# A change to a kernel

A Trainium2 kernel in Tile for eight cores. Each change is traced through the code before it is run; then its result is given, and at the end why.

## The inputs

From the reference program:

~~~python
kernel_name = 'mk_macaron_d1_jaxref_r8_ceed17'
~~~

The reference program's inputs, by name, type and shape, before any split over the cores:

~~~text
L0_attn_x: bfloat16 [4, 1024, 128]
L0_attn_Wqkv_w: bfloat16 [384, 128]
L0_attn_Wqkv_b: bfloat16 [384]
L0_attn_gn_w: bfloat16 [128]
L0_attn_gn_b: bfloat16 [128]
L0_attn_out_w: bfloat16 [128, 128]
L0_attn_out_b: bfloat16 [128]
L0_ffn_router_w: bfloat16 [16, 128]
L0_ffn_bias: bfloat16 [16]
L0_ffn_gate_w: bfloat16 [16, 128, 128]
L0_ffn_up_w: bfloat16 [16, 128, 128]
L0_ffn_down_w: bfloat16 [16, 128, 128]
L0_ffn_sh_gate_w: bfloat16 [128, 256]
L0_ffn_sh_up_w: bfloat16 [128, 256]
L0_ffn_sh_down_w: bfloat16 [256, 128]
~~~

## The kernel

This version passes the check below.

~~~python
import concourse.bass as bass
import concourse.tile as tile
from concourse import mybir
from concourse.libnrt import PhysicalAddress, get_dma_mask_from_physical, logical_to_physical_core_id
BF = mybir.dt.bfloat16
F16 = mybir.dt.float16
F32 = mybir.dt.float32
ALU = mybir.AluOpType
ACT = mybir.ActivationFunctionType
AX = mybir.AxisListType
POOL = mybir.EngineType.Pool
P = 128
NC = 4
T = 1024.0
DELTA = 0.25
GROUPS = [list(range(8))]
class Plan:
    def __init__(self, act_u, pool_g, pool_w, pe_w, pool_q, pairs, order):
        self.act_u, self.pool_g, self.pool_w, self.pe_w = act_u, pool_g, pool_w, pe_w
        self.pool_q, self.pairs = pool_q, pairs
        self.order = order.split()
        self.last_act = [t for t in self.order if t[0] in "sc" and t[1:].isdigit()][-1]
        self.u_banks = ("u0", "u1", "u2") if pe_w else ("u0", "u1", "u2", "m")
        self.first = {j: i for i, j in pairs.items()}
        dma = [i for i in range(2, 18) if i not in pe_w]
        self.expert = {i: e for e, i in enumerate([*pe_w, *dma])}
PLANS = (
    Plan({0, 2, 4, 7, 10, 12, 13, 15, 16, 17}, {0, 2, 4, 13}, {10, 7, 5, 15}, [4], [7, 8, 11, 15],
         {},
         "h1 r1 u0 r2 r3 s1 h0 r4 r5 u1 r6 u2 s0 r7 h3 g1 c0 h2 r8 s3 u4 g0 r9 u3 r10 s2 d1 r11 h5 g3 e1 c2 h4 r12 c4 "
         "d0 g2 u6 r13 u5 s4 u7 s5 e0 r14 h6 g4 r15 c7 r16 h7 g5 ct s6 u10 cts s7 u8 g6 h8 q7 c10 b4 g7 h9 q8 s8 u13 "
         "w4 u9 s9 q11 g8 h10 c13 d4 q15 h11 g9 u11 s10 u16 w2 s11 e4 h12 w7 g10 u12 c16 w3 h13 g11 s12 d2 d3 e2 w5 e3 "
         "s13 d7 w6 h14 w8 u14 c12 w11 h15 s14 g13 d6 w9 u15 g12 d5 s15 d11 h16 g14 c15 d8 h17 w10 x13 d9 s16 e11 g15 "
         "u17 x12 s17 d13 e8 g16 e6 w15 d12 c17 w14 d10 e9 e5 w16 e10 d14 e14 g17 e7 d16 y13 e16 d15 x17 e15 y12 e13 "
         "d17 y17 e12 e17 "),
    Plan({0, 2, 4, 7, 10, 12, 13, 15, 16, 17}, {0, 2, 4, 13}, {10, 7, 5, 15}, [4], [7, 8, 11, 15],
         {},
         "h1 r1 u0 r2 r3 s1 h0 r4 r5 u1 r6 u2 s0 r7 h3 g1 c0 h2 r8 s3 u4 g0 r9 u3 r10 s2 d1 r11 h5 g3 e1 c2 h4 r12 c4 "
         "d0 g2 u6 r13 u5 s4 u7 s5 e0 r14 h6 g4 r15 c7 r16 h7 g5 ct s6 u10 cts s7 u8 g6 h8 q7 c10 b4 g7 h9 q8 s8 u13 "
         "w4 u9 s9 q11 g8 h10 c13 d4 q15 h11 g9 u11 s10 u16 w2 s11 e4 h12 w7 g10 u12 c16 w3 h13 g11 s12 d2 d3 e2 w5 e3 "
         "s13 d7 w6 h14 w8 u14 c12 w11 h15 s14 g13 d6 w9 u15 g12 d5 s15 d11 h16 g14 c15 d8 h17 w10 x13 d9 s16 e11 g15 "
         "u17 x12 s17 d13 e8 g16 e6 w15 d12 c17 w14 d10 e9 e5 w16 e10 d14 e14 g17 e7 d16 y13 e16 d15 x17 e15 y12 e13 "
         "d17 y17 e12 e17 "),
)
def input_shard_spec():
    return {"L0_attn_x": (("core_a", "core_b"), "hbm", None)}
def route_to(arm, rank):
    phys = logical_to_physical_core_id(arm.logical - arm.logical % 8 + rank, arm.node_id_4, trn_type="TRN2")
    pa = PhysicalAddress.from_phys(phys, node_id=arm.node_id_4)
    mask = get_dma_mask_from_physical(int(arm) % 128, phys)
    return dict(pid=pa.pnc, routing_id=pa.rid, dma_engine_mask=mask), bin(mask).count("1")
def kernel(tc, ins, outs):
    nc = tc.nc
    out = outs[0]
    v = nc.vector
    MANUAL = {mybir.EngineType.PE, mybir.EngineType.Activation, mybir.EngineType.DVE, POOL}
    with (
        tc.manual_schedule(engines=MANUAL),
        tc.sbuf_pool(name="const", bufs=1) as cp,
        tc.sbuf_pool(name="work", bufs=2) as wp,
        tc.psum_pool(name="ps", bufs=2) as pp,
    ):
        xb = cp.tile([P, NC, P], BF, name="xb")
        rw = cp.tile([16, P], BF, name="rw")
        biasb = cp.tile([P, 16], BF, name="biasb")
        sg = cp.tile([P, 256], BF, name="sg")
        su = cp.tile([P, 256], BF, name="su")
        gw = cp.tile([P, 16, P], BF, name="gw")
        uw = cp.tile([P, 16, P], BF, name="uw")
        dw = cp.tile([P, 16, P], BF, name="dw")
        sd = cp.tile([P, 2, P], BF, name="sd")
        wqkv = cp.tile([P, 3, P], BF, name="wqkv")
        wo = cp.tile([P, P], BF, name="wo")
        bqkv = cp.tile([1, 384], BF, name="bqkv")
        gnw_c = cp.tile([P, 1], BF, name="gnw_c")
        gnb_c = cp.tile([P, 1], BF, name="gnb_c")
        bo = cp.tile([1, P], BF, name="bo")
        def gate_up(q):
            s = slice(4 * q, 4 * q + 4)
            nc.sync.dma_start(out=gw[:, s], in_=ins["L0_ffn_gate_w"][s].rearrange("e d f -> d e f"))
            nc.sync.dma_start(out=uw[:, s], in_=ins["L0_ffn_up_w"][s].rearrange("e d f -> d e f"))
        def down_w(q):
            s = slice(8 * q, 8 * q + 8)
            nc.sync.dma_start(out=dw[:, s], in_=ins["L0_ffn_down_w"][s].rearrange("e f d -> f e d"))
        nc.sync.dma_start(out=xb[:], in_=ins["L0_attn_x"][:].rearrange("b (p c) d -> p (b c) d", p=P))
        nc.sync.dma_start(out=rw[:], in_=ins["L0_ffn_router_w"][:, :])
        nc.sync.dma_start(out=sg[:], in_=ins["L0_ffn_sh_gate_w"][:, :])
        nc.sync.dma_start(out=su[:], in_=ins["L0_ffn_sh_up_w"][:, :])
        gate_up(0)
        nc.sync.dma_start(out=sd[:], in_=ins["L0_ffn_sh_down_w"][:].rearrange("(k f) d -> f k d", k=2))
        gate_up(1)
        gate_up(2)
        down_w(0)
        gate_up(3)
        down_w(1)
        def late_loads():
            nc.sync.dma_start(out=wqkv[:], in_=ins["L0_attn_Wqkv_w"][:].rearrange("(k o) d -> o k d", k=3))
        def small_loads():
            dma = nc.gpsimd.dma_start
            dma(out=biasb[:], in_=ins["L0_ffn_bias"][:].partition_broadcast(P))
            dma(out=bqkv[:], in_=ins["L0_attn_Wqkv_b"][:].rearrange("(o n) -> o n", o=1))
            dma(out=wo[:], in_=ins["L0_attn_out_w"][:, :])
            dma(out=gnw_c[:], in_=ins["L0_attn_gn_w"][:].rearrange("(p o) -> p o", o=1))
            dma(out=gnb_c[:], in_=ins["L0_attn_gn_b"][:].rearrange("(p o) -> p o", o=1))
            dma(out=bo[:], in_=ins["L0_attn_out_b"][:].rearrange("(o n) -> o n", o=1))
        dummy = cp.tile([P, 1], F32, name="dummy")
        onesf = cp.tile([P, P], F32, name="onesf")
        v.memset(onesf[:], 1.0)
        eps_ln = cp.tile([P, 1], F32, name="eps_ln")
        v.memset(eps_ln[:], 1e-5)
        eps_g = cp.tile([P, 1], F32, name="eps_g")
        v.memset(eps_g[:], 1e-5 / (T * T))
        nc.scalar.activation(dummy[:], eps_ln[:], ACT.Sqrt)
        identh = cp.tile([P, P], F16, name="identh")
        identb = cp.tile([P, P], BF, name="identb")
        tmpf = cp.tile([P, P], F32, name="tmpf")
        nc.gpsimd.affine_select(out=tmpf[:], in_=onesf[:], pattern=[[-1, P]], compare_op=ALU.is_equal,
                                fill=0.0, base=0, channel_multiplier=1)
        ones1 = cp.tile([1, P], F16, name="ones1")
        v.memset(ones1[:], 1.0)
        dinv = cp.tile([1, P], BF, name="dinv")
        v.memset(dinv[:], 1.0 / (128.0 * DELTA))
        negavg = cp.tile([P, P], BF, name="negavg")
        v.memset(negavg[:], -1.0 / 128.0)
        thr = cp.tile([P, NC, 4, 4], F32, name="thr")
        v.memset(thr[:], 1e-37)
        for g in range(1, 4):
            v.memset(thr[:, :, g, 0:g], 0.0)
        v.tensor_copy(identb[:], tmpf[:])
        v.tensor_copy(identh[:], tmpf[:])
        small_loads()
        biash = cp.tile([P, 16], F32, name="biash")
        nc.gpsimd.tensor_scalar(out=biash[:], in0=biasb[:], scalar1=0.5, scalar2=None, op0=ALU.add)
        neg1 = cp.tile([P, NC, 16], F32, name="neg1")
        for e in range(16):
            nc.gpsimd.memset(neg1[:, :, e:e + 1], -1.0 - e * 2.0 ** -23)
        xn2 = wp.tile([P, NC, P + 2], F16, name="xn2")
        nc.gpsimd.memset(xn2[:, :, P:P + 2], 1.0)
        bm0 = cp.tile([P, P], F32, name="bm0")
        nc.gpsimd.affine_select(out=bm0[:].rearrange("p (a b) -> p a b", b=4), in_=onesf[:].rearrange("p (a b) -> p a b", b=4),
                                pattern=[[-4, 32], [0, 4]], compare_op=ALU.is_ge, fill=0.0, base=0, channel_multiplier=1)
        bm = cp.tile([P, P], F32, name="bm")
        nc.gpsimd.affine_select(out=bm[:].rearrange("p (a b) -> p a b", b=4), in_=bm0[:].rearrange("p (a b) -> p a b", b=4),
                                pattern=[[4, 32], [0, 4]], compare_op=ALU.is_ge, fill=0.0, base=3, channel_multiplier=-1)
        res = [pp.tile([P, 2, P], F32, tag=f"res{k}", bufs=1, name=f"res{k}") for k in range(2)]
        def rc(c):
            return res[c // 2][:, c % 2, :]
        def resmm(c, lhsT, rhs):
            nc.tensor.matmul(rc(c), lhsT=lhsT, rhs=rhs, start=False, stop=True, skip_group_check=True)
        def pst(shape, dt, tag, name):
            return pp.tile(shape, dt, tag=tag, bufs=1, name=name)
        def layer_norm(src, by_pool=(), norm_src=None, dst=None, delta=0.0, on_act=(), hooks={}):
            norm_src = norm_src or src
            st = wp.tile([P, NC, 6], F32, name="st")
            mv = wp.tile([P, NC, 2], F32, name="mv")
            sd_, rstd, mn, nb = (wp.tile([P, NC], F32, name=n) for n in ("sd_", "rstd", "mn", "nb"))
            def hook(n):
                if n in hooks:
                    hooks[n]()
            def stats(c):
                v.bn_stats(out=st[:, c], in_=src(c))
            def aggr(c):
                v.bn_aggr(out=mv[:, c], in_=st[:, c])
            def root(k):
                h = slice(2 * k, 2 * k + 2)
                nc.scalar.activation(sd_[:, h], mv[:, h, 1], ACT.Sqrt, bias=eps_ln[:])
            def inverse(k):
                h = slice(2 * k, 2 * k + 2)
                v.reciprocal(rstd[:, h], sd_[:, h])
                if delta:
                    v.scalar_tensor_tensor(out=mn[:, h], in0=sd_[:, h], scalar=-delta, in1=mv[:, h, 0], op0=ALU.mult, op1=ALU.add)
                if 2 * k in on_act:
                    v.scalar_tensor_tensor(out=nb[:, h], in0=mn[:, h], scalar=-1.0, in1=rstd[:, h], op0=ALU.mult, op1=ALU.mult)
            def norm(c):
                one = slice(c, c + 1)
                if c in on_act:
                    nc.scalar.activation(dst[:, c, 0:P], norm_src(c), ACT.Identity, bias=nb[:, one], scale=rstd[:, one])
                    return
                mean = mn[:, one] if delta else mv[:, c, 0:1]
                eng = nc.gpsimd if c in by_pool else v
                eng.tensor_scalar(out=dst[:, c, 0:P], in0=norm_src(c), scalar1=mean, scalar2=rstd[:, one],
                                  op0=ALU.subtract, op1=ALU.mult)
            stats(0)
            stats(1)
            aggr(0)
            hook("s1")
            stats(2)
            aggr(1)
            root(0)
            stats(3)
            hook("s3")
            aggr(2)
            aggr(3)
            inverse(0)
            root(1)
            norm(0)
            hook("r1")
            norm(1)
            inverse(1)
            hook("i1")
            norm(2)
            norm(3)
            return rstd, sd_
        def preload(func, after):
            nc.scalar.activation(dummy[:], after, func, scale=0.0, bias=eps_ln[:])
        def transpose_half(k, src, dst, dt, ident, tag, copy):
            t = pst([P, 256], dt, tag, "tk")
            for c in range(2):
                nc.tensor.transpose(t[:, c * P:(c + 1) * P], src[:, 2 * k + c, 0:P], ident[:])
            copy(dst[:, 256 * k:256 * k + 256], t[:])
        def logits(xT):
            lg = pst([P, NC, 16], F32, "m", "lg")
            for c in range(NC):
                for rhs, first in ((rwT, True), (rwc, False)):
                    nc.tensor.matmul(lg[:, c, :], lhsT=xT[:, c * P:(c + 1) * P], rhs=rhs[:], start=first, stop=not first)
            return lg
        def scaled_tanh(lg, rstd):
            ls = wp.tile([P, NC, 16], F32, name="ls")
            v.tensor_tensor(out=ls[:], in0=lg[:], in1=rstd[:].unsqueeze(2).to_broadcast([P, NC, 16]), op=ALU.mult)
            th = wp.tile([P, NC, 16], F32, name="th")
            nc.scalar.activation(th[:], ls[:], ACT.Tanh, scale=0.5)
            return th
        def warm(n, tag, src=None, lhsT=None):
            for _ in range(n):
                t = pst([P, 512], F32, tag, "warm")
                rhs = identh[:].unsqueeze(1).to_broadcast([P, NC, P]) if src is None else src
                nc.tensor.matmul(t[:], lhsT=identh[:] if lhsT is None else lhsT, rhs=rhs, start=True, stop=True)
        xc = lambda c: xb[:, c, :]
        xT1 = wp.tile([P, 512], BF, name="xT1")
        rwT = cp.tile([P, 16], BF, name="rwT")
        rwc = cp.tile([P, 16], F16, name="rwc")
        xn1 = wp.tile([P, NC, P], F16, name="xn1")
        xnT1 = wp.tile([P, 512], F16, name="xnT")
        lg = {}
        warm(2, "u2")
        transpose_half(0, xb, xT1, BF, identb, "u0", nc.scalar.copy)
        tp = pst([P, 16], BF, "h0", "tp")
        nc.tensor.transpose(tp[:], rw[:], identb[0:16, 0:16])
        nc.scalar.copy(rwT[:], tp[:])
        def ln1_s3():
            transpose_half(1, xb, xT1, BF, identb, "u1", nc.scalar.copy)
            warm(1, "u2")
            cp_ = pst([P, 16], F32, "h1", "cp_")
            nc.tensor.matmul(cp_[:], lhsT=negavg[:], rhs=rwT[:], start=True, stop=True)
            nc.scalar.copy(rwc[:], cp_[:])
            warm(1, "u2")
            lg[1] = logits(xT1)
            for k in range(2):
                nc.tensor.matmul(res[k][:], lhsT=identb[:], rhs=xb[:, 2 * k:2 * k + 2, :], start=True, stop=True,
                                 skip_group_check=True)
        def silu_table(after):
            nc.scalar.activation(dummy[:], after[:, 0:1], ACT.Silu)
        rstd1, sd1 = layer_norm(xc, (), None, xn1, hooks={"s3": ln1_s3})
        silu_table(sd1[:, 2:3])
        th1 = scaled_tanh(lg[1], rstd1)
        for k in range(2):
            transpose_half(k, xn1, xnT1, F16, identh, ("u2", "h1")[k], v.tensor_copy)
        warm(1, "u1")
        sdh = cp.tile([P, 2, P], BF, name="sdh")
        def scale_sd():
            v.tensor_scalar(out=sdh[:], in0=sd[:], scalar1=0.5, scalar2=None, op0=ALU.mult)
        def route(th, result):
            s = wp.tile([P, NC, 16], F32, name="s")
            v.scalar_tensor_tensor(out=s[:], in0=th[:], scalar=0.5, in1=biash[:].unsqueeze(1).to_broadcast([P, NC, 16]),
                                   op0=ALU.mult, op1=ALU.add)
            sc = wp.tile([P, NC, 16], F32, name="sc")
            nc.gpsimd.tensor_scalar(out=sc[:], in0=th[:], scalar1=1.0, scalar2=0.5, op0=ALU.add, op1=ALU.mult)
            mk = wp.tile([P, NC, 16], F32, name="mk")
            nc.gpsimd.tensor_copy(mk[:], neg1[:])
            sv = s[:].rearrange("p c (g h l) -> p (c g) h l", g=4, h=2)
            yield
            mx = wp.tile([P, 16, 2], F32, name="mx")
            v.tensor_tensor(out=mx[:], in0=sv[:, :, :, 0], in1=sv[:, :, :, 1], op=ALU.max)
            yield
            sm = wp.tile([P, 16, 2], F32, name="sm")
            v.tensor_tensor(out=sm[:], in0=sv[:, :, :, 0], in1=sv[:, :, :, 1], op=ALU.add)
            yield
            cr = wp.tile([P, 16], F32, name="cr")
            v.tensor_tensor(out=cr[:], in0=mx[:, :, 0], in1=mx[:, :, 1], op=ALU.add)
            yield
            tm = wp.tile([P, 16], F32, name="tm")
            v.tensor_tensor(out=tm[:], in0=sm[:, :, 0], in1=sm[:, :, 1], op=ALU.max)
            yield
            gs = wp.tile([P, NC, 4], F32, name="gs")
            v.tensor_tensor(out=gs[:].rearrange("p c g -> p (c g)"), in0=tm[:], in1=cr[:], op=ALU.max)
            yield
            D = wp.tile([P, NC, 4, 4], F32, name="D")
            v.tensor_tensor(out=D[:], in0=gs[:].unsqueeze(2).to_broadcast([P, NC, 4, 4]),
                            in1=gs[:].unsqueeze(3).to_broadcast([P, NC, 4, 4]), op=ALU.subtract)
            yield
            B = wp.tile([P, NC, 4, 4], F32, name="B")
            v.tensor_tensor(out=B[:], in0=D[:], in1=thr[:], op=ALU.is_ge)
            yield
            rk = wp.tile([P, 16], F32, name="rk")
            v.tensor_reduce(out=rk[:], in_=B[:].rearrange("p c g h -> p (c g) h"), axis=AX.X, op=ALU.add)
            yield
            gm = wp.tile([P, 16], mybir.dt.int32, name="gm")
            v.tensor_scalar(out=gm[:], in0=rk[:], scalar1=1.5, scalar2=None, op0=ALU.is_lt)
            yield
            v.copy_predicated(mk[:].rearrange("p c (g l) -> p (c g) l", g=4), gm[:].unsqueeze(2).to_broadcast([P, 16, 4]),
                              s[:].rearrange("p c (g l) -> p (c g) l", g=4))
            yield
            t8 = wp.tile([P, NC, 8], F32, name="t8")
            for c in range(NC):
                v.max(out=t8[:, c], in_=mk[:, c])
            yield
            wu = wp.tile([P, NC, 16], F32, name="wu")
            ws = wp.tile([P, NC], F32, name="ws")
            for c in range(NC):
                v.scalar_tensor_tensor(out=wu[:, c], in0=mk[:, c], scalar=t8[:, c, 3:4], in1=sc[:, c], op0=ALU.is_ge, op1=ALU.mult,
                                       accum_out=ws[:, c:c + 1])
            yield
            ws2 = wp.tile([P, NC], F32, name="ws2")
            v.tensor_scalar(out=ws2[:], in0=ws[:], scalar1=1e-20, scalar2=None, op0=ALU.add)
            yield
            rs = wp.tile([P, NC], F32, name="rs")
            v.reciprocal(rs[:], ws2[:])
            yield
            cw = wp.tile([P, NC, 16], F16, name="cw")
            v.scalar_tensor_tensor(out=cw[:], in0=wu[:], scalar=1.25, in1=rs[:].unsqueeze(2).to_broadcast([P, NC, 16]),
                                   op0=ALU.mult, op1=ALU.mult)
            result["cw"] = cw
            yield
        def ffn(xnT, th, plan, after_s=None, after_r=None, loads=None):
            h, u, sl, uc, g, w, bc = ({} for _ in range(7))
            q0 = len(plan.pe_w)
            wB = wp.tile([P, 16, 512], F16, name="wB", bufs=1)
            gate = [sg[:, i * P:(i + 1) * P] for i in range(2)] + [gw[:, plan.expert[i], :] for i in range(2, 18)]
            up = [su[:, i * P:(i + 1) * P] for i in range(2)] + [uw[:, plan.expert[i], :] for i in range(2, 18)]
            down = [sdh[:, i, :] for i in range(2)] + [dw[:, plan.expert[i], :] for i in range(2, 18)]
            result = {}
            steps = route(th, result)
            npair = max(1, *(len(p.pairs) for p in PLANS))
            def slot(tiles, i, name, bufs):
                if i not in tiles:
                    head = plan.first.get(i, i)
                    if head in plan.pairs:
                        t = wp.tile([P, 2, 512], F16, name=name + "2", bufs=npair)
                        tiles[head, "pair"] = t
                        tiles[head], tiles[plan.pairs[head]] = t[:, 0, :], t[:, 1, :]
                    else:
                        t = wp.tile([P, 512], F16, name=name, bufs=bufs)
                        tiles[head] = t[:]
                return tiles[i]
            def broadcast(tile, i):
                e = plan.expert[i]
                for c in range(NC):
                    nc.tensor.transpose(tile[:, c * P:(c + 1) * P], result["cw"][:, c, e:e + 1].to_broadcast([P, P]), identh[:])
            def spread(queue, i):
                e = plan.expert[i]
                queue.dma_start(out=wB[:, e - q0, :], in_=cts[e:e + 1, :].unsqueeze(1).to_broadcast([1, P, 512]))
            ct = cts = None
            for task in plan.order:
                kind = task if task in ("ct", "cts") else task[0]
                i = -1 if kind == task else int(task[1:])
                if kind == "r":
                    next(steps)
                    if i == 7 and after_r:
                        after_r()
                elif kind == "ct":
                    ct = pp.tile([16, 512], F16, tag="m", bufs=1, name="ct")
                    for c in range(NC):
                        nc.tensor.transpose(ct[:, c * P:(c + 1) * P], result["cw"][:, c, :], identh[:])
                elif kind == "cts":
                    cts = wp.tile([16, 512], F16, name="cts")
                    v.tensor_copy(cts[:], ct[:])
                    for j in range(2, 18):
                        if j not in plan.pe_w and j not in plan.pool_q:
                            spread(nc.sync, j)
                    if loads:
                        loads()
                elif kind == "q":
                    spread(nc.gpsimd, i)
                elif kind == "h":
                    h[i] = pp.tile([P, 512], F32, tag=f"h{i % 2}", bufs=1, name=f"h{i}")
                    nc.tensor.matmul(h[i][:], lhsT=gate[i], rhs=xnT[:], start=True, stop=True)
                elif kind == "u":
                    u[i] = pp.tile([P, 512], F32, tag=plan.u_banks[i % len(plan.u_banks)], bufs=1, name=f"u{i}")
                    nc.tensor.matmul(u[i][:], lhsT=up[i], rhs=xnT[:], start=True, stop=True)
                elif kind == "b":
                    bc[i] = pp.tile([P, 512], F16, tag="m", bufs=1, name=f"b{i}")
                    broadcast(bc[i], i)
                elif kind == "B":
                    bc[i] = pp.tile([P, 2, 512], F16, tag="m", bufs=1, name=f"b{i}")
                    broadcast(bc[i][:, 0, :], i)
                    broadcast(bc[i][:, 1, :], plan.pairs[i])
                elif kind == "s":
                    sl[i] = wp.tile([P, 512], F16, name="sl", bufs=8)
                    nc.scalar.activation(sl[i][:], h[i][:], ACT.Silu)
                elif kind == "c":
                    uc[i] = wp.tile([P, 512], F16, name="uc", bufs=6)
                    nc.scalar.copy(uc[i][:], u[i][:])
                elif kind == "g":
                    eng = nc.gpsimd if i in plan.pool_g else v
                    eng.tensor_tensor(out=slot(g, i, "g", 18), in0=sl[i][:], in1=(uc if i in plan.act_u else u)[i][:], op=ALU.mult)
                elif kind == "v":
                    slot(w, i, "g2", 16)
                    by = bc[i] if i in plan.pe_w else wB[:, plan.expert[i] - q0:plan.expert[i] - q0 + 2, :]
                    v.tensor_tensor(out=w[i, "pair"][:], in0=g[i, "pair"][:], in1=by[:], op=ALU.mult)
                elif kind in "wxy":
                    t = slice(256 * (kind == "y"), 512 - 256 * (kind == "x"))
                    eng = nc.gpsimd if i in plan.pool_w else v
                    by = bc[i] if i in plan.pe_w else wB[:, plan.expert[i] - q0, :]
                    eng.tensor_tensor(out=slot(w, i, "g2", 16)[:, t], in0=g[i][:, t], in1=by[:, t], op=ALU.mult)
                elif kind in "de":
                    for c in (0, 1) if kind == "d" else (2, 3):
                        resmm(c, (w if i >= 2 else g)[i][:, c * P:(c + 1) * P], down[i])
                if kind in "sc" and task == plan.last_act and after_s:
                    after_s()
        wT0 = cp.tile([P, 512], BF, name="wT0")
        WoT = wT0[:, 384:512]
        def attn_weights():
            preload(ACT.Sqrt, xnT1[:, 0:1])
            t = pst([P, 512], BF, "h0", "t")
            for j in range(3):
                nc.tensor.transpose(t[:, j * P:(j + 1) * P], wqkv[:, j, :], identb[:])
            nc.tensor.transpose(t[:, 384:512], wo[:], identb[:])
            nc.scalar.copy(wT0[:], t[:])
        ffn(xnT1, th1, PLANS[0], attn_weights, scale_sd, late_loads)
        tw = pst([P, 384], F32, "h1", "tw")
        nc.tensor.matmul(tw[:], lhsT=identb[:], rhs=wT0[:, 0:384], start=True, stop=False)
        nc.tensor.matmul(tw[:], lhsT=negavg[:], rhs=wT0[:, 0:384], start=False, stop=False)
        nc.tensor.matmul(tw[:], lhsT=dinv[:], rhs=bqkv[:], start=False, stop=True)
        tq = pst([P, P], F32, "h0", "tq")
        nc.tensor.matmul(tq[:], lhsT=identb[:], rhs=wqkv[:, 0, :], start=True, stop=False)
        nc.tensor.matmul(tq[:], lhsT=wT0[:, 0:P], rhs=negavg[:], start=False, stop=False)
        nc.tensor.matmul(tq[:], lhsT=bqkv[:, 0:P], rhs=dinv[:], start=False, stop=True)
        wT = cp.tile([P, 384], F16, name="wT")
        wq = cp.tile([P, P], F16, name="wq")
        WqT, WkT, WvT = (wT[:, k * P:(k + 1) * P] for k in range(3))
        bmq = cp.tile([P, P], F32, name="bmq")
        nc.gpsimd.tensor_scalar(out=bmq[:], in0=bm[:], scalar1=0.25, scalar2=None, op0=ALU.mult)
        bmh = cp.tile([P, P], F16, name="bmh")
        nc.gpsimd.tensor_copy(bmh[:], bmq[:])
        layer_norm(rc, (), None, xn2, DELTA, on_act=(0, 1))
        nc.scalar.copy(wT[:], tw[:])
        nc.scalar.copy(wq[:], tq[:])
        G = pst([P, 130], F32, "m", "G")
        for c in range(NC):
            nc.tensor.matmul(G[:], lhsT=xn2[:, c, 0:P], rhs=xn2[:, c, :], start=(c == 0), stop=(c == 3))
        mine = cp.tile([P, 130], F16, name="mine")
        nc.scalar.activation(mine[:], G[:], ACT.Copy, scale=1.0 / T)
        oth = cp.tile([P, 130], F16, name="oth")
        with tc.collective(replica_groups=GROUPS, shared_outs=[oth[:]], sems=1, alternate_barrier_sems=True) as cc:
            (recv,) = cc.sems
            for arm in tc.SwitchCoreId([POOL], n=256):
                kw, n = route_to(arm, (arm.logical % 8) ^ 1)
                cc.remote_dma(oth[:], mine[:], remote_sem=recv, **kw)
            cc.wait_inc(recv, 16, acquire=[oth[:]])
        allo = [cp.tile([P, 8, 256], BF, name=f"allo{k}") for k in range(2)]
        WoTg = cp.tile([P, P], F16, name="WoTg")
        for k in range(2):
            nc.gpsimd.memset(allo[k][:], 0.0)
        cr_ps = pst([1, P], F32, "h1", "cr_ps")
        nc.tensor.matmul(cr_ps[:], lhsT=gnb_c[:], rhs=WoT, start=True, stop=True)
        gnwf = cp.tile([P, 1], F32, name="gnwf")
        v.tensor_copy(gnwf[:], gnw_c[:])
        v.tensor_scalar(out=WoTg[:], in0=WoT, scalar1=gnwf[:], scalar2=None, op0=ALU.mult)
        crow = cp.tile([1, P], F16, name="crow")
        v.tensor_tensor(out=crow[:], in0=cr_ps[:], in1=bo[:], op=ALU.add)
        xn2T = wp.tile([P, 512], F16, name="xn2T")
        for k in range(2):
            transpose_half(k, xn2, xn2T, F16, identh, ("h0", "h1")[k], (nc.scalar.copy, v.tensor_copy)[k])
        for k in range(2):
            nc.tensor.matmul(res[k][:], lhsT=ones1[:], rhs=crow[:].unsqueeze(1).to_broadcast([1, 2, P]), start=False, stop=True,
                             skip_group_check=True)
        U = [pst([P, P], F32, t, "U") for t in ("u0", "u1")]
        qb = pst([P, 2], F32, "u2", "qb")
        for k, src in enumerate((mine, oth)):
            for j in range(2):
                nc.tensor.matmul(U[j][:], lhsT=src[:, 0:P], rhs=(WqT, WvT)[j], start=(k == 0), stop=(k == 1))
            nc.tensor.matmul(qb[:], lhsT=WqT, rhs=src[:, P:P + 2], start=(k == 0), stop=(k == 1))
        Uv = cp.tile([P, P], F16, name="Uv")
        v.tensor_copy(Uv[:], U[1][:])
        Uq = cp.tile([P, P], F16, name="Uq")
        nc.scalar.copy(Uq[:], U[0][:])
        KV = pst([P, P], F32, "m", "KV")
        nc.tensor.matmul(KV[:], lhsT=WkT, rhs=Uv[:], start=True, stop=True)
        QQ = pst([P, P], F32, "h0", "QQ")
        nc.tensor.matmul(QQ[:], lhsT=WqT, rhs=Uq[:], start=True, stop=True)
        qbh = cp.tile([P, 2], F16, name="qbh")
        v.tensor_copy(qbh[:], qb[:])
        M = cp.tile([P, P], F16, name="M")
        v.tensor_tensor(out=M[:], in0=KV[:], in1=bm[:], op=ALU.mult)
        QQh = cp.tile([P, P], F16, name="QQh")
        nc.scalar.copy(QQh[:], QQ[:])
        R = pst([P, P], F32, "u0", "R")
        nc.tensor.matmul(R[:], lhsT=QQh[:], rhs=M[:], start=True, stop=True)
        N = pst([P, P], F32, "u1", "N")
        nc.tensor.matmul(N[:], lhsT=wq[:], rhs=M[:], start=True, stop=True)
        cb = pst([P, 2], F32, "h1", "cb")
        nc.tensor.matmul(cb[:], lhsT=M[:], rhs=qbh[:], start=True, stop=True)
        Nh = cp.tile([P, P], F16, name="Nh")
        nc.scalar.copy(Nh[:], N[:])
        cbs = cp.tile([P, 2], F16, name="cbs")
        nc.scalar.copy(cbs[:], cb[:])
        scr = cp.tile([P, P], F32, name="scr")
        r = cp.tile([P, 1], F32, name="r")
        v.scalar_tensor_tensor(out=scr[:], in0=R[:], scalar=1.0, in1=M[:], op0=ALU.mult, op1=ALU.mult, accum_out=r[:])
        ev = pst([P, 2], F32, "m", "ev")
        nc.tensor.matmul(ev[:], lhsT=bmh[:], rhs=cbs[:], start=True, stop=True)
        ev0 = pst([P, 2], F32, "h0", "ev0")
        nc.tensor.matmul(ev0[:, 0:1], lhsT=bmq[:], rhs=r[:], start=True, stop=True)
        Z = [pst([P, 256], F32, t, "Z") for t in ("u2", "u1")]
        for k in range(2):
            nc.tensor.matmul(Z[k][:], lhsT=Nh[:], rhs=xn2T[:, 256 * k:256 * k + 256], start=True, stop=True)
        nmu, nmu2, var, sdg, rstdg = (cp.tile([P, 1], F32, name=n) for n in ("nmu", "nmu2", "var", "sdg", "rstdg"))
        v.tensor_scalar(out=nmu[:], in0=ev[:, 0:1], scalar1=-1.0, scalar2=None, op0=ALU.mult)
        v.tensor_scalar(out=nmu2[:], in0=ev[:, 0:1], scalar1=nmu[:], scalar2=None, op0=ALU.mult)
        Zc = cp.tile([P, 512], F16, name="Zc")
        v.tensor_scalar(out=var[:], in0=ev0[:, 0:1], scalar1=nmu2[:], scalar2=0.0, op0=ALU.add, op1=ALU.max)
        nc.scalar.activation(sdg[:], var[:], ACT.Sqrt, bias=eps_g[:])
        v.tensor_scalar(out=Zc[:, 0:256], in0=Z[0][:], scalar1=nmu[:], scalar2=None, op0=ALU.add)
        nc.scalar.activation(Zc[:, 256:512], Z[1][:], ACT.Identity, bias=nmu[:])
        v.reciprocal(rstdg[:], sdg[:])
        aWoT = cp.tile([P, P], F16, name="aWoT")
        v.tensor_scalar(out=aWoT[:], in0=WoTg[:], scalar1=rstdg[:], scalar2=None, op0=ALU.mult)
        for c in range(NC):
            resmm(c, Zc[:, c * P:(c + 1) * P], aWoT[:])
        x2h = wp.tile([P, NC, P], F16, name="x2h")
        xT3 = wp.tile([P, 512], F16, name="xT3")
        xn3 = wp.tile([P, NC, P], F16, name="xn3")
        xnT3 = wp.tile([P, 512], F16, name="xnT")
        def half_copy(k):
            nc.scalar.copy(x2h[:, 2 * k:2 * k + 2, :], res[k][:])
        def ln3_s3():
            half_copy(1)
        def ln3_r1():
            transpose_half(0, x2h, xT3, F16, identh, "u0", v.tensor_copy)
            warm(1, "h0")
        def ln3_i1():
            transpose_half(1, x2h, xT3, F16, identh, "u1", v.tensor_copy)
        rstd3, sd3 = layer_norm(rc, (), lambda c: x2h[:, c, :], xn3,
                                hooks={"s1": lambda: half_copy(0), "s3": ln3_s3, "r1": ln3_r1, "i1": ln3_i1})
        silu_table(sd3[:, 2:3])
        lg3 = logits(xT3)
        th3 = scaled_tanh(lg3, rstd3)
        for k in range(2):
            transpose_half(k, xn3, xnT3, F16, identh, ("u2", "h1")[k], v.tensor_copy)
        warm(1, "u1")
        ffn(xnT3, th3, PLANS[1])
        fin = [cp.tile([P, 256], BF, name=f"fin{k}") for k in range(2)]
        nc.scalar.copy(fin[0][:], res[0][:].rearrange("p c d -> p (c d)"))
        v.tensor_copy(fin[1][:], res[1][:].rearrange("p c d -> p (c d)"))
        ov = out[:].rearrange("b s d -> (b s d)").rearrange("(r p k f) -> k p r f", r=8, p=P, k=2)
        with tc.collective(replica_groups=GROUPS, shared_outs=[a[:] for a in allo], sems=2, alternate_barrier_sems=True) as cc:
            for arm in tc.SwitchCoreId([POOL], n=256):
                rank = arm.logical % 8
                if rank:
                    kw, n = route_to(arm, 0)
                    for k in range(2):
                        cc.remote_dma(allo[k][:, rank, :], fin[k][:], remote_sem=cc.sems[k], **kw)
                else:
                    cc.wait_entry_barrier(synchronizes=[a[:] for a in allo])
                    total = sum(route_to(arm, other)[1] for other in range(1, 8))
                    for k in range(2):
                        cc.wait_inc(cc.sems[k], total, acquire=[allo[k][:]])
        for k in range(2):
            nc.scalar.dma_start(out=ov[k][:, 0, :], in_=fin[k][:])
        for k in range(2):
            nc.sync.dma_start(out=ov[k][:, 1:8, :], in_=allo[k][:, 1:8, :])
~~~

## The check

Each version is built for the chip and then run in the instruction-level simulator with its race detector on. The run must end, and the outputs must be finite and agree with the reference within bounds. A version can fail by a data race, a semaphore race, a deadlock, NaN or inf, wrong values, a read of memory that it has not written, or a refusal by the build. The simulator fills memory that was never written with NaN and refuses most reads of bytes that still belong to an earlier tile. Tile gives a tile its slot at its first write; tiles of one tag take their slots in the order in which the code first writes them, while other ready work may be reordered; a deadlock over slots is found when the kernel is built.

## Change 1, to the kernel above

~~~diff
--- before.py
+++ after.py
@@ -25,22 +25,22 @@
         dma = [i for i in range(2, 18) if i not in pe_w]
         self.expert = {i: e for e, i in enumerate([*pe_w, *dma])}
 PLANS = (
-    Plan({0, 2, 4, 7, 10, 12, 13, 15, 16, 17}, {0, 2, 4, 13}, {10, 7, 5, 15}, [4], [7, 8, 11, 15],
+    Plan({1, 3, 4, 6, 9, 11, 12, 13, 15, 17}, {11, 1, 3, 4}, {11, 4, 5, 14}, [6, 9], [4, 5, 8, 15, 16],
+         {12: 13},
+         "h1 r1 u0 r2 r3 s1 h0 r4 r5 u1 r6 u2 s0 r7 h3 r8 c1 h2 r9 g0 s3 g1 u4 r10 s2 u3 r11 h5 r12 c4 d0 h4 g2 c3 d1 "
+         "u7 r13 e0 s4 u5 g3 u6 s5 r14 h6 r15 e1 c6 r16 h7 g5 g4 ct s6 u9 cts s7 u8 g6 h8 q4 c9 b6 g7 h9 s8 q5 u12 w6 "
+         "u10 s9 q8 g8 h10 c12 b9 q15 g9 h11 s10 u11 q16 w9 u15 s11 w2 h12 d6 g10 c11 w4 d9 h13 s12 d2 x3 u14 w7 u13 "
+         "s13 g12 g11 h14 w8 c13 d4 h15 w10 d3 s14 d8 g13 u16 w5 s15 d10 y3 h16 g14 d7 c15 e7 h17 v12 w11 s16 e2 u17 "
+         "d5 s17 g15 e10 d12 d13 g16 e4 c17 e3 w14 e8 d11 x15 e9 e6 g17 e13 d15 x16 e5 e12 x17 e11 y17 d16 d14 y16 d17 "
+         "y15 e14 e17 e16 e15 "),
+    Plan({0, 1, 4, 8, 10, 12, 16, 17}, {0, 1, 4}, {2, 3, 10, 11, 13}, [4, 7], [2, 9, 11, 13, 15],
          {},
-         "h1 r1 u0 r2 r3 s1 h0 r4 r5 u1 r6 u2 s0 r7 h3 g1 c0 h2 r8 s3 u4 g0 r9 u3 r10 s2 d1 r11 h5 g3 e1 c2 h4 r12 c4 "
-         "d0 g2 u6 r13 u5 s4 u7 s5 e0 r14 h6 g4 r15 c7 r16 h7 g5 ct s6 u10 cts s7 u8 g6 h8 q7 c10 b4 g7 h9 q8 s8 u13 "
-         "w4 u9 s9 q11 g8 h10 c13 d4 q15 h11 g9 u11 s10 u16 w2 s11 e4 h12 w7 g10 u12 c16 w3 h13 g11 s12 d2 d3 e2 w5 e3 "
-         "s13 d7 w6 h14 w8 u14 c12 w11 h15 s14 g13 d6 w9 u15 g12 d5 s15 d11 h16 g14 c15 d8 h17 w10 x13 d9 s16 e11 g15 "
-         "u17 x12 s17 d13 e8 g16 e6 w15 d12 c17 w14 d10 e9 e5 w16 e10 d14 e14 g17 e7 d16 y13 e16 d15 x17 e15 y12 e13 "
-         "d17 y17 e12 e17 "),
-    Plan({0, 2, 4, 7, 10, 12, 13, 15, 16, 17}, {0, 2, 4, 13}, {10, 7, 5, 15}, [4], [7, 8, 11, 15],
-         {},
-         "h1 r1 u0 r2 r3 s1 h0 r4 r5 u1 r6 u2 s0 r7 h3 g1 c0 h2 r8 s3 u4 g0 r9 u3 r10 s2 d1 r11 h5 g3 e1 c2 h4 r12 c4 "
-         "d0 g2 u6 r13 u5 s4 u7 s5 e0 r14 h6 g4 r15 c7 r16 h7 g5 ct s6 u10 cts s7 u8 g6 h8 q7 c10 b4 g7 h9 q8 s8 u13 "
-         "w4 u9 s9 q11 g8 h10 c13 d4 q15 h11 g9 u11 s10 u16 w2 s11 e4 h12 w7 g10 u12 c16 w3 h13 g11 s12 d2 d3 e2 w5 e3 "
-         "s13 d7 w6 h14 w8 u14 c12 w11 h15 s14 g13 d6 w9 u15 g12 d5 s15 d11 h16 g14 c15 d8 h17 w10 x13 d9 s16 e11 g15 "
-         "u17 x12 s17 d13 e8 g16 e6 w15 d12 c17 w14 d10 e9 e5 w16 e10 d14 e14 g17 e7 d16 y13 e16 d15 x17 e15 y12 e13 "
-         "d17 y17 e12 e17 "),
+         "h0 r1 r2 r3 h1 r4 r5 s0 r6 u1 r7 s1 r8 h2 r9 c1 h3 r10 u0 r11 s2 u2 g1 r12 u4 s3 h4 r13 c0 h5 r14 s4 d1 r15 "
+         "g0 u3 g2 e1 s5 h6 r16 c4 g3 u5 ct s6 h7 g5 g4 u7 s7 u6 cts h8 g6 u8 q2 s8 b4 h9 g7 q9 c8 u9 h10 w4 s9 q11 "
+         "u10 g8 u11 s10 q13 g9 b7 c10 h11 q15 w7 h12 s11 u12 g10 w3 u13 x5 s12 d4 g11 h13 c12 d0 h14 x9 w2 d5 s13 w6 "
+         "u14 g12 u15 s14 h15 g13 d6 w10 d9 s15 h16 g14 d2 u16 s16 h17 g15 w13 u17 c16 d10 w8 d3 s17 d7 e4 g16 e2 d8 "
+         "c17 w11 x15 e6 e10 x12 d13 d15 x16 e7 g17 d12 d16 e0 x14 e3 x17 e8 d11 y12 d14 y15 d17 e11 y16 e13 y5 e15 "
+         "e16 y17 e12 y9 e5 e17 y14 e9 e14 "),
 )
 def input_shard_spec():
     return {"L0_attn_x": (("core_a", "core_b"), "hbm", None)}
@@ -53,7 +53,7 @@
     nc = tc.nc
     out = outs[0]
     v = nc.vector
-    MANUAL = {mybir.EngineType.PE, mybir.EngineType.Activation, mybir.EngineType.DVE, POOL}
+    MANUAL = {mybir.EngineType.PE, mybir.EngineType.Activation, mybir.EngineType.DVE, POOL, mybir.EngineType.SP}
     with (
         tc.manual_schedule(engines=MANUAL),
         tc.sbuf_pool(name="const", bufs=1) as cp,
~~~

### Trace

1. Hunks, in order.
 - `PLANS`, first entry: new `act_u`, `pool_g`, `pool_w`, `pe_w=[6, 9]`, `pool_q=[4, 5, 8, 15, 16]`, `pairs={12: 13}` and a new order. It touches banks h0, h1, u0 to u2 and m, tags sl, uc, g, g2, the new pair tiles, and wB.
 - `PLANS`, second entry: new sets, `pe_w=[4, 7]`, no pairs, new order, same banks and tags.
 - `MANUAL` gains `SP`, so the sync queue follows code order.

2. Expert map, first plan. `[*pe_w, *dma]` gives 6→0, 9→1, 2→2, 3→3, 4→4, 5→5, 7→6, 8→7, 10→8, 11→9, 12→10, 13→11, up to 17→15. Gate, up, down and cw all use the same e, so any permutation is consistent only if all 16 appear once; they do. With `q0 = 2`, `v12` reads `wB[:, 8:10, :]`, exactly the rows that the spreads of 12 and 13 write. Neither is in `pool_q`, so sync writes both. The last wB index is 13 of 16.

3. Are the generator steps complete? `route` yields 16 times, the last after `cw`. Both orders hold r1 to r16 once each, with `ct` after r16. `scale_sd` fires at r7 of layer one, before d0 there.

4. Can Pool meet PSUM? `pool_g` is {11,1,3,4} and {0,1,4}; every member is in its plan's `act_u`, so in1 is the SBUF `uc`. `pool_w` is {11,4,5,14} and {2,3,10,11,13}; none is in `pe_w`, so `by` is wB. This agrees with the Trainium skill's PSUM rule that GpSimd has no PSUM access.

5. Bank reuse with five in-order queues: a slot cycle can arise if a new tile is written, in code order, before the old tile's last reader.
 - Plan 0, h: h3 after s1, h2 after s0, h5 after s3, h4 after s2, h6 after s4, h7 after s5. Middle: h10 after s8, h11 after s9. End: h16 after s14, h17 after s15.
 - Plan 0, u0 bank: u0/g0, u3/c3, u6/c6, u9/c9, u12/c12, u15. Each next u follows the named reader ("c9 b6 g7 h9 s8 q5 u12").
 - u1 bank: u1/c1, u4/c4, u7/g7, u10/g10, u13/c13, u16. "b6 g7 … w6 u10" and "g10 c11 … u13" hold.
 - u2 bank: u2/g2, u5/g5, u8/g8, u11/c11, u14/g14, u17. "g14 d7 c15 e7 h17 v12 w11 s16 e2 u17" holds.
 - m: ct, read by cts; b6 after cts; w6; then b9; w9. G comes after the whole ffn.

6. Plan 1 likewise. h2 follows s0, h3 follows s1, h10 follows s8, h13 follows s11, h17 follows s15. Bank u0: c0 before u3, g3 before u6, g6 before u9, g9 before u12, c12 before u15. Bank u1: c1 before u4, c4 before u7, g7 before u10, c10 before u13, g13 before u16. Bank u2: g2 before u5, g5 before u8, c8 before u11, g11 before u14, g14 before u17. Bank m: cts, b4, w4, b7, w7 in that order. No edge points forward.

7. Is each operand written first? Plan 0 has one c per `act_u` member, each ahead of its g: c12 before g12, c11 before g11, c17 before g17. Products: w6, w9, w2, w4, w7, w8, w10, w5, w11, w14, v12, and x/y for 3, 15, 16, 17: all sixteen experts. q4 precedes w4, q5 w5, q8 w8, q15 x15, q16 x16. d and e each count 18; d3 follows x3 and e3 follows y3; d12 follows v12; the tail "y15 e14 e17 e16 e15" follows its y's. Plan 1: eight c's, x/y for 5, 9, 12, 14, 15, 16, 17, whole w for 2, 3, 4, 6, 7, 8, 10, 11, 13; d and e count 18; d5 follows x5, e5 follows y5, and "y14 e9 e14" closes. All five of its q's precede use.

8. The rings. sl has 8: in plan 0 the ninth silu, s8, comes after g1; s12 after g4; s17 after g9. uc has 6: c11 comes after g1, c17 after g6; plan 1's c17 after g0. g has 18: layer one uses 16 singles, layer two 18.

9. The pair: g12 allocates `name + "2"`, that is "g2", shape [P, 2, 512], `bufs=npair` = 1. But `slot(w, i, "g2", 16)` already uses "g2" with 16 buffers and [P, 512]. Does the shared name break something? If names serve as tags, tiles of one tag share slots sized to the largest. Layer one then writes 14 single w tiles plus one pair g tile: 15, within 16. w6 is first and asks for 16. Slots grow from 1 KiB to 2 KiB, about 16 KiB more per partition; wB 16, g 18, g2 32, sl 8, uc 6 and the constants stay far below the limit. Were the pair's `bufs=1` to govern the tag, g12 would need w6 released, whose reader e6 stands behind d12, which needs v12: a cycle. The allocator's treatment of two counts under one tag is not printed, so this remains a risk and not a finding. The w pair gets "g22", one buffer, used once.

10. Pair data: g12 stores both halves, so g13 finds the tile made by g12, half 1. Both g's run on DVE, before v12 on DVE. `w[12]` and `w[13]` are its halves, and d13/e13 read `w[13]` with `down[13]`. Shapes for v12 are [P, 2, 512] on all three operands, all F16 in SBUF.

11. SP in code order: weight loads wait for no data; then nine spreads in layer one wait for cts; then wqkv. `attn_weights` fires at `last_act`, which is c17, after the wqkv load in code. Its "h0" tile follows s16, the reader of h16. Layer two's first sync spread waits for the release of layer one's wB, whose readers all come earlier. The last sync stores follow the collective's acquire of allo. Issue order is not used as completion: Tile still places the semaphores, and the Trainium skill's DMA rule that a dependent DMA waits for the earlier one's full count is met by those waits.

12. Weighing: all dependencies run backward in code order, operands are legal, and expert indices agree. The riskiest new access is g12's pair tile under the shared name "g2"; it is closed by `slot(w, i, "g2", 16)` if the tag keeps sixteen slots, and otherwise would surface as a build refusal or a slot cycle. The forecast is a pass.

Verdict before the run: it passes the check (chance of passing: 73 in 100).

### Result

The version was refused by the build.

~~~text
AssertionError: In a pool, same tags must have the same bufs, align_bytes and offset, but bufs 1 != 16 or align_bytes 32 != 32 or offset None != None for g2
~~~

## Trying a fix

Step 9 found it. For g12, `name + "2"` makes tag "g2" with `bufs=npair`, the message's 1; the 16 is `slot(w, i, "g2", 16)`, first asked for by w6. The entry `{12: 13}` set it off. The pair needs a tag of its own.

~~~diff
--- before.py
+++ after.py
@@ -336,5 +336,5 @@
                     head = plan.first.get(i, i)
                     if head in plan.pairs:
-                        t = wp.tile([P, 2, 512], F16, name=name + "2", bufs=npair)
+                        t = wp.tile([P, 2, 512], F16, name=name + "pair", bufs=npair)
                         tiles[head, "pair"] = t
                         tiles[head], tiles[plan.pairs[head]] = t[:, 0, :], t[:, 1, :]
~~~

The pair tiles become "gpair" and "g2pair", tags that no other line uses, each with one buffer and one tile; "g2" keeps 16 buffers of single width. The two pair tiles add 4 KiB per partition, far within the space. The build stopped early, so a fault in the new orders or in the manual SP queue could still be hidden, but the retraced reuses all point backward. A pass is likely. Chance of passing: 84 in 100.

The patched version passed the check.

The run confirms the cure: with a tag of its own, the pair keeps its one buffer and `g2` its sixteen, and the new orders and the SP entry in `MANUAL` pass the check together. Neither was tested alone, and the patched version was not run on a chip. Nothing of the change is given up and no order is added. Renaming "g2" in both `slot(w, i, "g2", 16)` calls would also separate the tags.

## Why change 1 failed

All tiles of one tag in one pool need the same `bufs`; the build's message states this rule, and it decides the case. In this kernel a tile's name serves as its tag when none is given. In the passing kernel both plans have `{}` for `pairs`, so `head in plan.pairs` is never true and the pair path of `slot` never runs.

On a chip. The build refuses this version, so no program exists and nothing reaches a chip.

The trace in hindsight. Step 9 found the exact spot. It then went wrong by weighing only two readings, sixteen shared slots or one slot with a cycle, and called the clash "a risk and not a finding". Nothing printed supported a pool that takes two counts under one tag. Two different `bufs` values for one tag are a contradiction and should have been counted as a likely refusal.

Step 12 repeated the error: it called the tile "closed by `slot(w, i, "g2", 16)` if the tag keeps sixteen slots", though that call is the one whose count conflicts. It did mention a build refusal, but still forecast a pass. The cycle through e6 and d12 in step 9 never arises, since the build stops at the allocation. The expert map, the ring counts for sl and uc and the 14 single products recount correctly, and the run of the patched version bears out the bank and queue orders.

To carry over. When a change switches on a dormant branch that builds tile names by adding a suffix, write out every resulting name in that pool and compare `bufs` wherever two paths give the same name. Two counts under one tag in one pool are refused by the build, and by its message so are two values of `align_bytes` or `offset`.
